# A change to a kernel

A Trainium2 kernel in Tile for eight cores. Each change is traced through the code before it is run; then its result is given, and at the end why.

## The inputs

From the reference program:

~~~python
kernel_name = 'mk_adaln_ffn_d1_seqx_r4_ec64cc'
~~~

The reference program's inputs, by name, type and shape, before any split over the cores:

~~~text
x: bfloat16 [64, 64, 1024]
cond_128: bfloat16 [64, 128]
fside_S_0: bfloat16 [64]
L0_cond_weight: bfloat16 [64, 16, 9]
L0_cond_c_weight: bfloat16 [64, 128]
L0_ffn_gate_w: bfloat16 [1025, 3]
L0_ffn_gate_b: bfloat16 [3]
L0_ffn_w1: bfloat16 [3, 1024, 1024]
L0_ffn_b1: bfloat16 [3, 1024]
L0_ffn_w2: bfloat16 [3, 1024, 1024]
L0_ffn_b2: bfloat16 [3, 1024]
~~~

## The kernel

This version passes the check below. Lines that stand in the diff are not repeated here, as marked.

~~~python
import ml_dtypes
import numpy as np
# ... lines 3 to 9 stand in the diff
F32 = mybir.dt.float32
ALU = mybir.AluOpType
ACT = mybir.ActivationFunctionType
AX = mybir.AxisListType
def input_shard_spec():
# ... lines 15 to 34 stand in the diff
    ph = lambda q: logical_to_physical_core_id(q, arm.node_id_4, trn_type="TRN2")
    return lg % 8, ph(lg), lambda r: ph(lg - lg % 8 + r)
def kernel(tc, ins, outs):
    nc = tc.nc
    x, cond, cbias = ins["x"], ins["cond_128"], ins["fside_S_0"]
    cw, ccw = ins["L0_cond_weight"], ins["L0_cond_c_weight"]
    gw, gb = ins["L0_ffn_gate_w"], ins["L0_ffn_gate_b"]
    w1, b1, w2, b2 = ins["L0_ffn_w1"], ins["L0_ffn_b1"], ins["L0_ffn_w2"], ins["L0_ffn_b2"]
    out = outs[0]
    const_d = nc.inline_tensor(consts(), name="const_c")
    V = nc.vector
    OK = "the indices are computed in range"
    def load_regs(ap, eng, hi):
        return nc.values_load_multi_w_load_instructions(ap, engines=[eng], min_val=0, max_val=hi, skip_runtime_bounds_check_because=OK)[1]
    man = tc.manual_schedule()
    man.__enter__()
    with tc.sbuf_pool(name="cst", bufs=1) as cst, tc.sbuf_pool(name="wk", bufs=2) as wk:
        w1p_cm = tc.sbuf_pool(name="w1p", bufs=1)
# ... lines 53 to 59 stand in the diff
        warm = cst.tile([128, 512], BF, name="warm")
        V.memset(warm[:], 0.0)
        ones = cst.tile([128, 1], F32, name="ones")
        V.memset(ones[:], 1.0)
        V.memset(xp[:, :, 0:4], 0.0)
        V.memset(xp[:, :, 1028:1040], 0.0)
        hush = cst.tile([128, 2], F32, name="hush")
        nc.scalar.activation(hush[:, 0:1], ones[:], ACT.Exp)
        for p in range(4):
            nc.sync.dma_start(out=xp[:, p, 4:1028], in_=x[2 * p:2 * p + 2].rearrange("n c l -> (n c) l"))
        ccn = cst.tile([64, 128], BF, name="ccn")
# ... lines 71 to 97 stand in the diff
            ps0 = pa.tile([128, 4, 512], F32, name="ps0", tag="ps")
            def heat(n):
# ... lines 100 to 109 stand in the diff
            for k in range(9):
                for r in range(4):
                    ps = su[32 * r:32 * r + 32, 0, 64 * k:64 * k + 64] if k < 8 else su[32 * r:32 * r + 32, 1, 0:64]
                    nc.tensor.matmul(ps, wm[:, 8 - k].rearrange("o c i -> o (c i)"), ident[0:64, 0:64], start=True, stop=True, skip_group_check=True, tile_position=(0, 32 * r))
            heat(4)
# ... lines 115 to 124 stand in the diff
                    s0, s1 = max(0, u - 8), min(7, u)
                    for r in range(4):
                        nc.tensor.matmul(
# ... lines 128 to 263 stand in the diff
            for e in range(3):
# ... lines 265 to 304 stand in the diff
            V.tensor_tensor(out=lg[:], in0=lg[:], in1=bc3(mx[:]), op=ALU.subtract)
            nc.scalar.activation(E[:], lg[:], ACT.Exp)
            nc.scalar.activation(hush[:, 1:2], ones[:], ACT.Tanh)
        def gates_2():
            sc = cst.tile([128, 4, 8], F32, name="sc")
            c = lambda i: sc[:, :, i:i + 1]
            e = lambda i: E[:, :, i:i + 1]
            V.tensor_tensor(out=c(1), in0=e(0), in1=e(1), op=ALU.max)
            V.tensor_tensor(out=c(0), in0=e(0), in1=e(1), op=ALU.min)
            V.tensor_reduce(out=c(3), in_=E[:], op=ALU.add, axis=AX.X)
            V.tensor_tensor(out=c(2), in0=c(1), in1=e(2), op=ALU.min)
            V.tensor_tensor(out=c(4), in0=c(1), in1=e(2), op=ALU.max)
            V.reciprocal(c(3), c(3))
            V.tensor_tensor(out=c(5), in0=c(0), in1=c(2), op=ALU.max)
            V.tensor_tensor(out=sc[:, :, 4:6], in0=sc[:, :, 4:6], in1=c(3).to_broadcast([128, 4, 2]), op=ALU.mult)
# ... lines 320 to 369 stand in the diff
                c = C[:, p, k, e:e + 1]
# ... lines 371 to 377 stand in the diff
                    b = o()
                    V.tensor_tensor(out=b[:], in0=t[:], in1=a[:], op=ALU.add)
                else:
                    nc.scalar.activation(t[:], zb[:], ACT.Tanh if e == 0 else ACT.Gelu)
                    b = o()
                    if n:
                        V.scalar_tensor_tensor(out=b[:], in0=t[:], scalar=c, in1=a[:], op0=ALU.mult, op1=ALU.add)
                    else:
                        V.tensor_scalar(out=b[:], in0=t[:], scalar1=c, scalar2=None, op0=ALU.mult)
                a = b
            at[u] = a
        def l1_tr(u):
            hf, p, k = u
            tp = pz.tile([128, 4, 128], BF, name="tp")
            for j in range(4):
                nc.tensor.transpose(tp[:, j, :], at[u][:, 128 * j:128 * j + 128], ident[:])
            nc.scalar.copy(actT[p, k][:, 4 * hf:4 * hf + 4, :], tp[:])
        xbs = {}
        def xbias(p, exs=(0, 1, 2)):
            if 0 in exs:
# ... lines 398 to 412 stand in the diff
                l1_act(units[0])
            else:
                l1_bias(u)
# ... lines 416 to 486 stand in the diff
~~~

## The check

Each version is built for the chip and then run in the instruction-level simulator with its race detector on. The run must end, and the outputs must be finite and agree with the reference within bounds. A version can fail by a data race, a semaphore race, a deadlock, NaN or inf, wrong values, a read of memory that it has not written, or a refusal by the build. The simulator fills memory that was never written with NaN and refuses most reads of bytes that still belong to an earlier tile. Tile gives a tile its slot at its first write; tiles of one tag take their slots in the order in which the code first writes them, while other ready work may be reordered; a deadlock over slots is found when the kernel is built. The race detector takes semaphore waits and drains, with what follows from them, as order. Queue order serves between TensorE's matmuls and transposes, except in the row-tile case below; on another engine it does not order a compute instruction's write after an earlier compute instruction's read, whatever the distance. It also counts as data races, when nothing orders them, two engines on one PSUM bank and 32-partition quadrant, reads included; two matmuls from different row tiles of one tiling mode into one bank and quadrant; and two Pool instructions in which different Q7 cores both read or both write the same 16 partitions, the cores being counted from each operand's start partition. A wait on an engine's compute instruction covers its earlier compute instructions. Most reads of SBUF or PSUM bytes last written under another tensor's name are refused, padding included.

## Change 1, to the kernel above

~~~diff
--- before.py
+++ after.py
@@ -3,7 +3,6 @@
 from concourse import mybir, bass
 from concourse.libnrt import TRN2_NUM_CORES_PER_NODE as NODE, PhysicalAddress, get_dma_mask_from_physical, logical_to_physical_core_id
 from concourse.kernels.custom_comms.operand import DstId, remote_transfer
-from concourse.kernels.custom_comms.mesh import tile_mesh_allgather_device
 I32 = mybir.dt.int32
 ET = mybir.EngineType
 BF = mybir.dt.bfloat16
@@ -15,20 +14,16 @@
     ax = ("core_a", "core_b", "hbm")
     return {"x": (ax, None, None), "cond_128": (ax, None)}
 def consts():
-    c = np.zeros((128, 192), np.float32)
+    c = np.zeros((128, 160), np.float32)
     c[:, 0:128] = np.eye(128)
-    k = c[:, 128:]
-    k[:, 0:8] = np.arange(8)
-    k[:8, 8:16] = np.triu(np.ones((8, 8)), 1)
-    k[:, 16:24] = 1
-    k[:, 24:33] = [0, 0, 0, 2, 2, 2, 1, 1, 1]
-    k[:8, 33] = np.arange(8)
-    k[:, 34] = np.arange(128) % 64
-    k[:, 35:38] = np.arange(3)
-    k[:, 38:46] = [2, 2, 4, 4, 6, 6, 8, 8]
-    k[:, 46:50] = [1, 3, 5, 7]
-    k[:, 56] = np.arange(128) // 16 % 2 == 0
-    k[:, 57] = np.arange(128) // 16 % 2 == 1
+    k, q = c[:, 128:], np.arange(128)
+    k[:, 0] = q // 16 % 2 == 0
+    k[:, 1] = q // 16 % 2 == 1
+    k[:, 2] = (q % 32 >= 4) & (q % 32 < 8)
+    k[:, 3] = (q % 32 < 4) * 1.0 - k[:, 2]
+    k[:, 4:8] = (q % 32 < 8)[:, None] & (q[:, None] % 4 == np.arange(4))
+    k[:8, 8:16] = np.eye(8)
+    k[:, 16:22] = [2, 2, 2, 1, 1, 1]
     return c.astype(ml_dtypes.bfloat16)
 def cores(arm):
     lg = arm.logical % NODE
@@ -53,7 +48,7 @@
         w1p = w1p_cm.__enter__()
         wn = cst.tile([64, 16, 9], BF, name="wn")
         nc.sync.dma_start(out=wn[:], in_=cw[:, :, :])
-        cb = cst.tile([128, 192], BF, name="cb")
+        cb = cst.tile([128, 160], BF, name="cb")
         nc.sync.dma_start(out=cb[:], in_=const_d[:])
         ident = cb[:, 0:128]
         xp = cst.tile([128, 4, 1040], BF, name="xp", tag="xp")
@@ -71,27 +66,23 @@
         nc.gpsimd.dma_start(out=ccn[:], in_=ccw[:, :])
         cn = cst.tile([8, 128], BF, name="cn")
         nc.gpsimd.dma_start(out=cn[:], in_=cond[:, :])
-        biasb = cst.tile([128, 64], BF, name="biasb")
-        nc.gpsimd.dma_start(out=biasb[:], in_=cbias[:].unsqueeze(0).to_broadcast([128, 64]))
+        biasb = cst.tile([1, 64], BF, name="biasb")
+        nc.gpsimd.dma_start(out=biasb[:], in_=cbias[:].unsqueeze(0))
         gwm = cst.tile([128, 8, 3], BF, name="gwm")
         nc.gpsimd.dma_start(out=gwm[:], in_=gw[0:1024, :].rearrange("(m s) e -> m s e", s=8))
         gwl = cst.tile([128, 3], BF, name="gwl")
         nc.gpsimd.dma_start(out=gwl[:], in_=gw[1024:1025, :].to_broadcast([128, 3]))
         gbb = cst.tile([128, 3], BF, name="gbb")
         nc.gpsimd.dma_start(out=gbb[:], in_=gb[:].unsqueeze(0).to_broadcast([128, 3]))
-        W1 = []
-        for hf in range(2):
-            W1.append(w1p.tile([128, 3, 8, 512], BF, name=f"w1_{hf}"))
-            for e in range(3):
-                nc.sync.dma_start(out=W1[hf][:, e], in_=w1[e, :, 512 * hf:512 * hf + 512].rearrange("(m s) f -> m s f", s=8))
-            if hf == 0:
-                b1b = cst.tile([128, 3, 1024], BF, name="b1b")
-                nc.sync.dma_start(out=b1b[:], in_=b1[:, :].unsqueeze(0).to_broadcast([128, 3, 1024]))
-        hT = cst.tile([128, 8, 8, 64], BF, name="hT", tag="hT")
+        W1 = [w1p.tile([128, 3, 8, 512], BF, name=f"w1_{hf}") for hf in range(2)]
+        def load_w1(hf, e):
+            nc.sync.dma_start(out=W1[hf][:, e], in_=w1[e, :, 512 * hf:512 * hf + 512].rearrange("(m s) f -> m s f", s=8))
+        for e in range(3):
+            load_w1(0, e)
+        load_w1(1, 0)
+        hT = w1p.tile([128, 8, 8, 64], BF, name="hT")
         h0lo = cst.tile([128, 8, 8], BF, name="h0lo")
-        h0f = cst.tile([128, 8, 8], F32, name="h0f")
         A = cst.tile([128, 8, 2], F32, name="A")
-        ctxb = cst.tile([128, 8, 64], F32, name="ctxb")
         wr = cst.tile([128, 9, 64], BF, name="wr")
         with tc.psum_pool(name="pa", bufs=2) as pa:
             su = pa.tile([128, 4, 512], F32, name="su", tag="ps")
@@ -100,10 +91,10 @@
                 for _ in range(n):
                     nc.tensor.matmul(ps0[:, 3, :], warm[:, 0:128], warm[:], start=True, stop=True)
             wm = cst.tile([64, 9, 2, 16], BF, name="wm")
-            ck = cst.tile([128, 64], F32, name="ck")
-            V.tensor_copy(ck[:], cb[:, 128:192])
+            ck = cst.tile([128, 32], F32, name="ck")
+            V.tensor_copy(ck[:], cb[:, 128:160])
             for c in range(2):
-                V.tensor_scalar(out=wm[:, :, c, :], in0=wn[:].rearrange("o i k -> o k i"), scalar1=ck[0:64, 56 + c:57 + c], scalar2=None, op0=ALU.mult)
+                V.tensor_scalar(out=wm[:, :, c, :], in0=wn[:].rearrange("o i k -> o k i"), scalar1=ck[0:64, c:c + 1], scalar2=None, op0=ALU.mult)
             heat(8)
             nc.tensor.matmul(su[:, 2, 0:64], ccn[:], ident[0:64, 0:64], start=True, stop=True)
             nc.tensor.matmul(su[:, 2, 64:72], cn[:], ident[0:8, 0:8], start=True, stop=True)
@@ -115,10 +106,28 @@
             V.tensor_copy(wr[:, 0:5, :], su[:, 0, 0:320].rearrange("p (k c) -> p k c", c=64))
             nc.scalar.copy(wr[:, 5:8, :], su[:, 0, 320:512].rearrange("p (k c) -> p k c", c=64))
             nc.scalar.copy(wr[:, 8, :], su[:, 1, 0:64])
-            cwT = cst.tile([128, 72], BF, name="cwT")
-            V.tensor_copy(cwT[:], su[:, 2, 0:72])
-            cTb = cst.tile([128, 8, 128], BF, name="cTb", tag="at00")
-            V.tensor_copy(cTb[:], cwT[:, 64:72].unsqueeze(2).to_broadcast([128, 8, 128]))
+            ones32 = cst.tile([1, 32], BF, name="ones32")
+            V.memset(ones32[:], 1.0)
+            cTr = cst.tile([128, 2, 32], BF, name="cTr")
+            V.memset(cTr[:], 0.0)
+            cwT = cst.tile([128, 64], BF, name="cwT")
+            V.tensor_copy(cwT[:], su[:, 2, 0:64])
+            for g in range(2):
+                V.tensor_copy(cTr[:, :, 4 * g:4 * g + 4], su[:, 2, 64:72].rearrange("m (p i) -> m i p", i=2))
+            sel = cst.tile([128, 4, 128], BF, name="sel")
+            V.tensor_copy(sel[:], cb[:, 132:136].unsqueeze(2).to_broadcast([128, 4, 128]))
+            for r in range(4):
+                cx = su[32 * r:32 * r + 32, 3, 0:32]
+                co = slice(32 * (r % 2), 32 * (r % 2) + 32)
+                nc.tensor.matmul(cx, cTr[:, r // 2, :], cwT[:, co], start=True, stop=False, skip_group_check=True, tile_position=(0, 32 * r))
+                nc.tensor.matmul(cx, ones32[:], biasb[:, co], start=False, stop=True, skip_group_check=True, tile_position=(0, 32 * r))
+            chi = cst.tile([128, 32], BF, name="chi")
+            clo = cst.tile([128, 32], F32, name="clo")
+            ctx = cst.tile([128, 8, 32], BF, name="ctx")
+            V.tensor_copy(chi[:], su[:, 3, 0:32])
+            V.tensor_scalar(out=clo[:], in0=su[:, 3, 0:32], scalar1=ck[:, 2:3], scalar2=None, op0=ALU.mult)
+            V.scalar_tensor_tensor(out=ctx[:], in0=chi[:].unsqueeze(1).to_broadcast([128, 8, 32]), scalar=ck[:, 3:4],
+                                   in1=clo[:].unsqueeze(1).to_broadcast([128, 8, 32]), op0=ALU.mult, op1=ALU.add)
             for p in range(4):
                 ps = pa.tile([128, 4, 512], F32, name="ps") if p else ps0
                 for u in range(16):
@@ -128,136 +137,86 @@
                             ps[:, r, s0 * 32:(s1 + 1) * 32],
                             xp[32 * r:32 * r + 32, p, u:u + 1017:8],
                             wr[32 * r:32 * r + 32, 8 - u + s0:8 - u + s1 + 1, 32 * (r % 2):32 * (r % 2) + 32],
-                            start=(u == 0), stop=(u == 15), skip_group_check=True)
-                if p == 0:
-                    for n in range(8):
-                        nc.tensor.matmul(su[:, 3, 64 * n:64 * n + 64], cTb[:, n, :], cwT[:, 0:64], start=True, stop=True)
-                    V.tensor_tensor(out=ctxb[:], in0=su[:, 3, :].rearrange("p (n c) -> p n c", n=8), in1=biasb[:].unsqueeze(1).to_broadcast([128, 8, 64]), op=ALU.add)
-                nc.scalar.copy(h0f[:, 2 * p:2 * p + 2, :], ps[:, 0:4:2, 0:256:32])
+                            start=(u == 0), stop=False, skip_group_check=True)
+                for r in range(4):
+                    nc.tensor.matmul(ps[:, r, 0:256], sel[32 * r:32 * r + 32, p, :], ctx[32 * r:32 * r + 32].rearrange("j s c -> j (s c)"), start=False, stop=True, skip_group_check=True)
                 for n2 in range(2):
                     n = 2 * p + n2
-                    pv = ps[:, 2 * n2:2 * n2 + 2, 0:256].rearrange("p h (s c) -> p h s c", c=32)
-                    V.tensor_tensor(out=hT[:, :, n, :].rearrange("p s (h c) -> p h s c", h=2), in0=pv,
-                                    in1=ctxb[:, n, :].rearrange("p (h c) -> p h c", h=2).unsqueeze(2).to_broadcast([128, 2, 8, 32]), op=ALU.add)
+                    V.tensor_copy(hT[:, :, n, :].rearrange("p s (h c) -> p h s c", h=2), ps[:, 2 * n2:2 * n2 + 2, 0:256].rearrange("p h (s c) -> p h s c", c=32))
                     if n < 7:
                         junk = wk.tile([128, 8, 64], BF, name="junk", tag="t", bufs=3)
                         nc.scalar.activation(junk[:, :, 0:19], hT[:, :, n, 0:19], ACT.Abs, accum_out=A[:, n, 0:1])
                         nc.scalar.activation(junk[:, :, 19:64], hT[:, :, n, 19:64], ACT.Abs, accum_out=A[:, n, 1:2])
-            V.tensor_tensor(out=h0f[:], in0=h0f[:], in1=ctxb[:, :, 0:1].to_broadcast([128, 8, 8]), op=ALU.add)
-            V.tensor_tensor(out=h0lo[:], in0=h0f[:], in1=hT[:, :, :, 0].rearrange("p s n -> p n s"), op=ALU.subtract)
+                V.tensor_tensor(out=h0lo[:, 2 * p:2 * p + 2, :], in0=ps[:, 0:4:2, 0:256:32], in1=hT[:, :, 2 * p:2 * p + 2, 0].rearrange("p s n -> p n s"), op=ALU.subtract)
             V.tensor_reduce(out=A[:, 7, 0:1], in_=hT[:, :, 7, 0:19], op=ALU.add, axis=AX.XY, apply_absolute_value=True)
             V.tensor_reduce(out=A[:, 7, 1:2], in_=hT[:, :, 7, 19:64], op=ALU.add, axis=AX.XY, apply_absolute_value=True)
-        hs = cst.tile([128, 8, 8, 64], BF, name="hs")
-        info = cst.tile([8, 16], F32, name="info")
-        infb = cst.tile([8, 18], BF, name="infb")
-        ir = cst.tile([1, 3, 8], I32, name="ir")
-        ohx = cst.tile([8, 8, 64], BF, name="ohx")
-        with tc.psum_pool(name="pb", bufs=1) as pb:
-            g0 = pb.tile([8, 3], F32, name="g0")
+        pz_cm = tc.psum_pool(name="pz", bufs=2)
+        pz = pz_cm.__enter__()
+        gt = pz.tile([128, 512], F32, name="gt", bufs=1)
+        g0, gs, rows = gt[0:8, 0:3], gt[0:8, 8:10], gt[0:1, 16:32].rearrange("a (b k) -> a b k", k=2)
+        glog, ginf = gt[:, 32:44].rearrange("t (p e) -> t p e", p=4), gt[:, 64:104].rearrange("t (p e) -> t p e", p=4)
+        for s in range(8):
+            nc.tensor.matmul(g0, hT[:, s, :, 0], gwm[:, s, :], start=(s == 0), stop=False, skip_group_check=True)
+        for s in range(8):
+            nc.tensor.matmul(g0, h0lo[:, :, s], gwm[:, s, :], start=False, stop=(s == 7), skip_group_check=True)
+        for j in range(2):
+            nc.tensor.matmul(gs[:, j:j + 1], A[:, :, j], ones[:], start=True, stop=True, skip_group_check=True)
+        for p in range(4):
             for s in range(8):
-                nc.tensor.matmul(g0[:], hT[:, s, :, 0], gwm[:, s, :], start=(s == 0), stop=False)
-            for s in range(8):
-                nc.tensor.matmul(g0[:], h0lo[:, :, s], gwm[:, s, :], start=False, stop=(s == 7))
-            gs = pb.tile([8, 2], F32, name="gs")
-            for j in range(2):
-                nc.tensor.matmul(gs[:, j:j + 1], A[:, :, j], ones[:], start=True, stop=True)
-            hot = pb.tile([128, 512], F32, name="hot")
-            def heat2(n):
-                for _ in range(n):
-                    nc.tensor.matmul(hot[:], warm[:, 0:128], warm[:], start=True, stop=True)
-            heat2(5)
-            iota, tri, one8 = ck[0:8, 0:8], ck[0:8, 8:16], ck[0:8, 16:24]
-            L = cst.tile([8, 3], F32, name="L")
-            d = cst.tile([8, 8], F32, name="d")
-            B = cst.tile([8, 3], F32, name="B")
-            M = cst.tile([8, 3], F32, name="M")
-            H = cst.tile([8, 2, 4], F32, name="H")
-            od = cst.tile([8, 2, 3, 8], F32, name="od")
-            Lo = cst.tile([8, 3], F32, name="Lo")
-            V.memset(B[:], 0.0)
-            V.memset(M[:, 0:1], 6.0)
-            V.memset(M[:, 2:3], 7.0)
-            V.memset(H[:], 0.0)
-            V.memset(od[:], 0.0)
-            V.memset(Lo[:], 0.0)
-            V.tensor_copy(infb[:, 17:18], ck[0:8, 33:34])
-            V.tensor_tensor(out=L[:], in0=g0[:], in1=gbb[0:8, :], op=ALU.add)
-            V.tensor_scalar(out=d[:, 0:1], in0=gs[:, 0:1], scalar1=1.0 / (19 * 1024), scalar2=1e-8, op0=ALU.mult, op1=ALU.add)
-            V.tensor_scalar(out=d[:, 1:2], in0=gs[:, 1:2], scalar1=1.0 / (45 * 1024), scalar2=None, op0=ALU.mult)
-            V.tensor_scalar(out=L[:], in0=L[:], scalar1=d[:, 0:1], scalar2=None, op0=ALU.mult)
-            V.reciprocal(d[:, 2:3], d[:, 0:1])
-            V.scalar_tensor_tensor(out=L[:], in0=gwl[0:8, :], scalar=d[:, 1:2], in1=L[:], op0=ALU.mult, op1=ALU.add)
-            V.tensor_tensor(out=info[:, 0:1], in0=d[:, 1:2], in1=d[:, 2:3], op=ALU.mult)
-            Q = cst.tile([8, 3, 2], F32, name="Q")
-            L0 = L[:, 0:1].to_broadcast([8, 2])
-            V.tensor_tensor(out=Q[:, 0, :], in0=L0, in1=L[:, 1:3], op=ALU.is_ge)
-            V.tensor_tensor(out=Q[:, 1:3, 0], in0=L0, in1=L[:, 1:3], op=ALU.is_lt)
-            V.tensor_tensor(out=Q[:, 1, 1:2], in0=L[:, 1:2], in1=L[:, 2:3], op=ALU.is_ge)
-            V.tensor_tensor(out=Q[:, 2, 1:2], in0=L[:, 1:2], in1=L[:, 2:3], op=ALU.is_lt)
-            W = cst.tile([8, 3], F32, name="W")
-            V.tensor_tensor(out=W[:], in0=Q[:, :, 0], in1=Q[:, :, 1], op=ALU.add)
-            V.tensor_tensor(out=info[:, 1:10].rearrange("b (k e) -> b k e", k=3), in0=W[:].unsqueeze(1).to_broadcast([8, 3, 3]),
-                            in1=ck[0:8, 24:33].rearrange("b (k e) -> b k e", k=3), op=ALU.is_equal)
-            X = info[:, 1:4]
-            RC = pb.tile([8, 2, 3], F32, name="RC")
-            nc.tensor.matmul(RC[:, 1, :], one8, X, start=True, stop=True)
-            nc.tensor.matmul(RC[:, 0, :], tri, X, start=True, stop=True)
-            heat2(6)
-            V.tensor_copy(Lo[:, 1:2], X[:, 0:1])
-            V.tensor_scalar(out=Lo[:, 0:1], in0=X[:, 0:1], scalar1=-1.0, scalar2=1.0, op0=ALU.mult, op1=ALU.add)
-            lf = cst.tile([8, 3], F32, name="lf")
-            lx = cst.tile([8, 3], F32, name="lx")
-            t0 = cst.tile([8, 3], F32, name="t0")
-            t1 = cst.tile([8, 3], F32, name="t1")
-            V.tensor_tensor(out=od[:, 0], in0=RC[:, 1, :].unsqueeze(2).to_broadcast([8, 3, 8]), in1=ck[0:8, 38:46].unsqueeze(1).to_broadcast([8, 3, 8]), op=ALU.is_ge)
-            V.tensor_tensor(out=od[:, 1, :, 0:4], in0=RC[:, 1, :].unsqueeze(2).to_broadcast([8, 3, 4]), in1=ck[0:8, 46:50].unsqueeze(1).to_broadcast([8, 3, 4]), op=ALU.is_equal)
-            V.tensor_reduce(out=H[:, :, 1:4], in_=od[:], op=ALU.add, axis=AX.X)
-            V.tensor_tensor(out=lf[:], in0=RC[:, 0, :], in1=H[:, 0, 1:4], op=ALU.is_equal)
-            V.tensor_tensor(out=B[:, 1:3], in0=H[:, 0, 0:2], in1=H[:, 0, 1:3], op=ALU.add)
-            V.tensor_scalar(out=M[:, 1:2], in0=H[:, 1, 1:2], scalar1=6.0, scalar2=None, op0=ALU.add)
-            V.tensor_tensor(out=lx[:], in0=X, in1=lf[:], op=ALU.mult)
-            V.tensor_tensor(out=t0[:], in0=RC[:, 0, :], in1=B[:], op=ALU.add)
-            V.tensor_tensor(out=lf[:], in0=lf[:], in1=M[:], op=ALU.mult)
-            V.scalar_tensor_tensor(out=t1[:], in0=H[:, 1, 1:4], scalar=1.0, in1=Lo[:], op0=ALU.subtract, op1=ALU.add)
-            V.tensor_reduce(out=d[:, 3:4], in_=lx[:], op=ALU.add, axis=AX.X)
-            V.tensor_tensor(out=t0[:], in0=t0[:], in1=lf[:], op=ALU.max)
-            V.tensor_scalar(out=t1[:], in0=t1[:], scalar1=-1.0, scalar2=None, op0=ALU.mult)
-            V.tensor_tensor(out=t0[:], in0=t0[:], in1=X, op=ALU.mult)
-            S = info[:, 10:16].rearrange("b (k e) -> b k e", k=2)
-            V.scalar_tensor_tensor(out=S[:, 0, :], in0=t1[:], scalar=d[:, 3:4], in1=Lo[:], op0=ALU.mult, op1=ALU.add)
-            V.tensor_reduce(out=d[:, 4:5], in_=t0[:], op=ALU.add, axis=AX.X)
-            V.tensor_tensor(out=t1[:], in0=X, in1=S[:, 0, :], op=ALU.add)
-            oh = cst.tile([8, 2, 8], F32, name="oh")
-            V.tensor_scalar(out=oh[:, 0, :], in0=iota, scalar1=d[:, 4:5], scalar2=None, op0=ALU.is_equal)
-            V.tensor_scalar(out=oh[:, 1, :], in0=iota, scalar1=d[:, 4:5], scalar2=2.0, op0=ALU.is_equal, op1=ALU.mult)
-            V.tensor_scalar(out=S[:, 1, :], in0=t1[:], scalar1=-1.0, scalar2=1.0, op0=ALU.mult, op1=ALU.add)
-            rows = pb.tile([1, 3, 8], F32, name="rows")
-            nc.tensor.matmul(rows[:, 0, :], ck[0:8, 33:34], oh[:, 0, :], start=True, stop=True)
+                nc.tensor.matmul(glog[:, p, :], hT[:, s, 2 * p:2 * p + 2, :].rearrange("m n c -> m (n c)"), gwm[:, s, :], start=(s == 0), stop=(s == 7), skip_group_check=True)
+        hot = pz.tile([128, 512], F32, name="z", bufs=3)
+        def heat2(n):
+            for _ in range(n):
+                nc.tensor.matmul(hot[:], warm[:, 0:128], warm[:], start=True, stop=True)
+        L = cst.tile([8, 3], F32, name="L")
+        d = cst.tile([8, 4], F32, name="d")
+        m = cst.tile([8, 2], F32, name="m")
+        S = cst.tile([8, 2], F32, name="S")
+        ir = cst.tile([1, 8, 2], I32, name="ir")
+        V.tensor_tensor(out=L[:], in0=g0, in1=gbb[0:8, :], op=ALU.add)
+        V.tensor_scalar(out=d[:, 0:1], in0=gs[:, 0:1], scalar1=1.0 / (19 * 1024), scalar2=1e-8, op0=ALU.mult, op1=ALU.add)
+        V.tensor_scalar(out=d[:, 1:2], in0=gs[:, 1:2], scalar1=1.0 / (45 * 1024), scalar2=None, op0=ALU.mult)
+        V.tensor_scalar(out=L[:], in0=L[:], scalar1=d[:, 0:1], scalar2=None, op0=ALU.mult)
+        V.scalar_tensor_tensor(out=L[:], in0=gwl[0:8, :], scalar=d[:, 1:2], in1=L[:], op0=ALU.mult, op1=ALU.add)
+        V.tensor_tensor(out=m[:, 0:1], in0=L[:, 0:1], in1=L[:, 1:2], op=ALU.min)
+        V.tensor_tensor(out=m[:, 1:2], in0=L[:, 1:2], in1=L[:, 2:3], op=ALU.min)
+        V.tensor_tensor(out=S[:, 0:1], in0=L[:, 0:1], in1=m[:, 1:2], op=ALU.is_lt)
+        V.tensor_tensor(out=S[:, 1:2], in0=m[:, 0:1], in1=L[:, 2:3], op=ALU.is_lt)
+        heat2(8)
+        for k in range(2):
+            nc.tensor.matmul(rows[:, :, k], S[:, k:k + 1], ck[0:8, 8:16], start=True, stop=True, skip_group_check=True)
+        heat2(4)
+        V.tensor_copy(ir[:], rows)
+        regs = lambda eng: [r for b in (0, 2) for r in load_regs(ir[0:1, b:(2 if b == 0 else 8), :].rearrange("a b k -> a (b k)"), eng, 1)]
+        re, rs = regs(ET.PE), regs(ET.SP)
+        inf = cst.tile([8, 10], F32, name="inf")
+        infb = cst.tile([8, 10], BF, name="infb")
+        Q = cst.tile([8, 3, 2], F32, name="Q")
+        W = cst.tile([8, 3], F32, name="W")
+        oc = cst.tile([8, 8, 64], BF, name="oc")
+        V.tensor_copy(oc[:], cb[0:8, 136:144].unsqueeze(2).to_broadcast([8, 8, 64]))
+        L0 = L[:, 0:1].to_broadcast([8, 2])
+        V.tensor_tensor(out=Q[:, 0, :], in0=L0, in1=L[:, 1:3], op=ALU.is_ge)
+        V.tensor_tensor(out=Q[:, 1:3, 0], in0=L0, in1=L[:, 1:3], op=ALU.is_lt)
+        V.tensor_tensor(out=Q[:, 1, 1:2], in0=L[:, 1:2], in1=L[:, 2:3], op=ALU.is_ge)
+        V.tensor_tensor(out=Q[:, 2, 1:2], in0=L[:, 1:2], in1=L[:, 2:3], op=ALU.is_lt)
+        V.reciprocal(d[:, 2:3], d[:, 0:1])
+        V.tensor_tensor(out=W[:], in0=Q[:, :, 0], in1=Q[:, :, 1], op=ALU.add)
+        V.tensor_tensor(out=inf[:, 0:1], in0=d[:, 1:2], in1=d[:, 2:3], op=ALU.mult)
+        V.tensor_tensor(out=inf[:, 2:8].rearrange("b (k e) -> b k e", k=2), in0=W[:].unsqueeze(1).to_broadcast([8, 2, 3]),
+                        in1=ck[0:8, 16:22].rearrange("b (k e) -> b k e", k=2), op=ALU.is_equal)
+        V.tensor_scalar(out=inf[:, 8:10], in0=W[:, 0:3:2], scalar1=0.0, scalar2=None, op0=ALU.is_equal)
+        V.tensor_copy(infb[:], inf[:])
+        V.tensor_tensor(out=infb[:, 1:2], in0=inf[:, 0:1], in1=infb[:, 0:1], op=ALU.subtract)
+        one = lambda ap: ap.rearrange("m a f -> m (a f)")
+        b1m = cst.tile([128, 4, 2, 1024], BF, name="b1m")
+        b2b = cst.tile([128, 3, 1024], BF, name="b2b")
+        for p in range(4):
             for k in range(2):
-                for e in range(1, 3):
-                    nc.tensor.matmul(rows[:, 1 + k, :], S[:, k, e:e + 1], oh[:, e - 1, :], start=(e == 1), stop=(e == 2))
-            heat2(3)
-            V.tensor_copy(ir[:], rows[:])
-            rn = load_regs(ir[0:1, 0, :], ET.DVE, 7)
-            for q in range(8):
-                V.tensor_copy(hs[:, :, q, :], hT[:, :, bass.ds(rn[q], 1), :].rearrange("m s n c -> m s (n c)"))
-            re = load_regs(ir[0:1, 1:3, :].rearrange("a k b -> a (k b)"), ET.PE, 2)
-            rd = load_regs(ir[0:1, 1:3, :].rearrange("a k b -> a (k b)"), ET.DVE, 2)
-            rs = load_regs(ir[0:1, 0, :], ET.SP, 7)
-            sa, sb = load_regs(ir[0:1, 2, 6:8], ET.SP, 2)
-            V.tensor_copy(infb[:, 0:16], info[:])
-            V.tensor_tensor(out=infb[:, 16:17], in0=info[:, 0:1], in1=infb[:, 0:1], op=ALU.subtract)
-            V.tensor_copy(ohx[:], oh[:, 0, :].unsqueeze(2).to_broadcast([8, 8, 64]))
-        lhs = lambda p, s: hs[:, s, 2 * p:2 * p + 2, :].rearrange("m n c -> m (n c)")
-        one = lambda ap: ap.rearrange("m a f -> m (a f)")
-        b1m = cst.tile([128, 1024], BF, name="b1m")
-        for h, r in ((0, sa), (1, sb)):
-            nc.sync.dma_start(out=b1m[64 * h:64 * h + 64, :], in_=b1[bass.ds(r, 1), :].to_broadcast([64, 1024]))
-        w1x = []
-        def load_w1x(hf):
-            w1x.append(w1p.tile([128, 8, 512], BF, name=f"w1x{hf}", tag="w1x"))
-            nc.sync.dma_start(out=w1x[hf][:], in_=w1[bass.ds(sb, 1), :, 512 * hf:512 * hf + 512].rearrange("a (m s) f -> m (a s) f", s=8))
-        load_w1x(0)
+                for i in range(2):
+                    nc.sync.dma_start(out=b1m[64 * i:64 * i + 64, p, k, :], in_=b1[k:k + 2, :][bass.ds(rs[2 * (2 * p + i) + k], 1), :].to_broadcast([64, 1024]))
+            if p < 2:
+                load_w1(1, 1 + p)
         W2 = []
         def load_w2(dh):
             W2.append(cst.tile([128, 3, 8, 512], BF, name=f"w2_{dh}"))
@@ -265,40 +224,23 @@
                 nc.sync.dma_start(out=W2[dh][:, e], in_=w2[e, :, 512 * dh:512 * dh + 512].rearrange("(j p) d -> p j d", p=128))
         load_w2(0)
         load_w2(1)
-        xr, w2x = [], []
-        b2b = cst.tile([128, 3, 1024], BF, name="b2b")
-        def load_rest():
-            nc.sync.dma_start(out=b2b[:], in_=b2[:, :].unsqueeze(0).to_broadcast([128, 3, 1024]))
-            for p in range(4):
-                xr.append(wk.tile([128, 1024], BF, name="xr", bufs=4))
-                for h in range(2):
-                    nc.sync.dma_start(out=xr[p][64 * h:64 * h + 64, :], in_=x[bass.ds(rs[2 * p + h], 1)].rearrange("n c l -> (n c) l"))
-            for dh, (tag, w) in enumerate((("hT", 512), ("xp", 520))):
-                w2x.append(cst.tile([128, 8, w], BF, name=f"w2x{dh}", tag=tag))
-                nc.sync.dma_start(out=w2x[dh][:, :, 0:512], in_=w2[bass.ds(sb, 1), :, 512 * dh:512 * dh + 512].rearrange("a (j p) d -> p (a j) d", p=128))
+        nc.sync.dma_start(out=b2b[:], in_=b2[:, :].unsqueeze(0).to_broadcast([128, 3, 1024]))
         K = cst.tile([128, 4, 3], F32, name="K")
         C = cst.tile([128, 4, 2, 3], F32, name="C")
-        C2 = cst.tile([128, 4, 2], F32, name="C2")
-        ti = cst.tile([128, 4, 18], F32, name="ti")
-        rowf = cst.tile([128, 4], F32, name="rowf")
-        def gates_mm(pz):
-            gt = pz.tile([128, 4, 32], F32, name="gt", bufs=1)
+        C2 = cst.tile([128, 4], F32, name="C2")
+        ti = cst.tile([128, 4, 10], F32, name="ti")
+        def gates_mm():
             for p in range(4):
-                oc = ohx[:, 2 * p:2 * p + 2, :].rearrange("b i c -> b (i c)")
-                nc.tensor.matmul(gt[:, p, 0:18], oc, infb[:], start=True, stop=True)
-                for s in range(8):
-                    nc.tensor.matmul(gt[:, p, 20:23], lhs(p, s), gwm[:, s, :], start=(s == 0), stop=(s == 7))
-            return gt
+                nc.tensor.matmul(ginf[:, p, :], oc[:, 2 * p:2 * p + 2, :].rearrange("b i c -> b (i c)"), infb[:], start=True, stop=True, skip_group_check=True)
         lg = cst.tile([128, 4, 3], F32, name="lg")
         t3 = cst.tile([128, 4, 3], F32, name="t3")
         mx = cst.tile([128, 4, 1], F32, name="mx")
         E = cst.tile([128, 4, 3], F32, name="E")
         bc3 = lambda a: a.to_broadcast([128, 4, 3])
-        def gates_1(gt):
-            V.tensor_copy(ti[:], gt[:, :, 0:18])
-            V.tensor_tensor(out=lg[:], in0=gt[:, :, 20:23], in1=gbb[:].unsqueeze(1).to_broadcast([128, 4, 3]), op=ALU.add)
-            V.scalar_tensor_tensor(out=rowf[:], in0=gt[:, :, 17], scalar=64.0, in1=ck[:, 34:35].to_broadcast([128, 4]), op0=ALU.mult, op1=ALU.add)
-            V.tensor_tensor(out=ti[:, :, 0:1], in0=ti[:, :, 0:1], in1=ti[:, :, 16:17], op=ALU.add)
+        def gates_1():
+            V.tensor_copy(ti[:], ginf)
+            V.tensor_tensor(out=lg[:], in0=glog, in1=gbb[:].unsqueeze(1).to_broadcast([128, 4, 3]), op=ALU.add)
+            V.tensor_tensor(out=ti[:, :, 0:1], in0=ti[:, :, 0:1], in1=ti[:, :, 1:2], op=ALU.add)
             V.tensor_tensor(out=t3[:], in0=gwl[:].unsqueeze(1).to_broadcast([128, 4, 3]), in1=bc3(ti[:, :, 0:1]), op=ALU.mult)
             V.tensor_tensor(out=lg[:], in0=lg[:], in1=t3[:], op=ALU.add)
             V.tensor_reduce(out=mx[:], in_=lg[:], op=ALU.max, axis=AX.X)
@@ -320,50 +262,34 @@
             V.scalar_tensor_tensor(out=c(6), in0=c(4), scalar=1e-8, in1=c(5), op0=ALU.add, op1=ALU.add)
             V.reciprocal(c(6), c(6))
             V.tensor_tensor(out=sc[:, :, 4:6], in0=sc[:, :, 4:6], in1=c(6).to_broadcast([128, 4, 2]), op=ALU.mult)
-            V.tensor_tensor(out=K[:], in0=ti[:, :, 4:7], in1=bc3(c(4)), op=ALU.mult)
-            V.tensor_tensor(out=t3[:], in0=ti[:, :, 7:10], in1=bc3(c(5)), op=ALU.mult)
+            V.tensor_tensor(out=K[:], in0=ti[:, :, 2:5], in1=bc3(c(4)), op=ALU.mult)
+            V.tensor_tensor(out=t3[:], in0=ti[:, :, 5:8], in1=bc3(c(5)), op=ALU.mult)
             V.tensor_tensor(out=K[:], in0=K[:], in1=t3[:], op=ALU.add)
-            V.tensor_tensor(out=C[:], in0=ti[:, :, 10:16].rearrange("t p (k e) -> t p k e", k=2), in1=K[:].unsqueeze(2).to_broadcast([128, 4, 2, 3]), op=ALU.mult)
-            V.tensor_scalar(out=C2[:], in0=C[:, :, :, 2], scalar1=0.5, scalar2=None, op0=ALU.mult)
-        every = cst.tile([128, 8, 4], F32, name="every")
-        rowi = cst.tile([128, 8, 4], I32, name="rowi")
-        rowj = cst.tile([128, 2, 2, 8], I32, name="rowj")
-        rowl = cst.tile([128, 3, 4], I32, name="rowl")
-        def share_rows():
-            tile_mesh_allgather_device(tc, every[:], rowf[:], "R p f -> S p R f", replica_groups=[list(range(8))])
-        def row_index():
-            for r in range(8):
-                V.tensor_scalar(out=rowi[:, r, :], in0=every[:, r, :], scalar1=512.0 * r, scalar2=None, op0=ALU.add)
-            V.tensor_copy(rowl[:], rowi[:, 5:8, :])
-            for dh in range(2):
-                V.tensor_scalar(out=rowj[:, dh], in0=rowi[:, :, 2:4].rearrange("t r p -> t p r"), scalar1=2.0, scalar2=float(dh), op0=ALU.mult, op1=ALU.add)
+            V.tensor_copy(C[:, :, 0, 0], K[:, :, 0])
+            V.tensor_copy(C[:, :, 1, 2], K[:, :, 2])
+            V.tensor_tensor(out=C[:, :, :, 1], in0=ti[:, :, 8:10], in1=K[:, :, 1:2].to_broadcast([128, 4, 2]), op=ALU.mult)
+            V.tensor_scalar(out=C2[:], in0=K[:, :, 2], scalar1=0.5, scalar2=None, op0=ALU.mult)
         actT = {(p, k): cst.tile([128, 8, 128], BF, name=f"at{p}{k}", tag=f"at{p}{k}") for p in range(4) for k in range(2)}
         units = [(hf, p, k) for hf in range(2) for p in range(4) for k in range(2)]
         zt, at = {}, {}
-        pz_cm = tc.psum_pool(name="pz", bufs=2)
-        pz = pz_cm.__enter__()
         def l1_mm(u):
             hf, p, k = u
             z = zt[u] = pz.tile([128, 512], F32, name="z", bufs=3)
-            for s in range(8):
-                st = dict(start=(s == 0), stop=(s == 7))
-                if (p, k) == (3, 1):
-                    st["skip_group_check"] = True
-                    nc.tensor.matmul(z[0:64, :], hs[:, s, 6, :], one(W1[hf][:, bass.ds(re[8 + 6], 1), s, :]), **st)
-                    nc.tensor.matmul(z[64:128, :], hs[:, s, 7, :], w1x[hf][:, s, :], **st)
-                else:
-                    nc.tensor.matmul(z[:], lhs(p, s), one(W1[hf][:, bass.ds(re[8 * k + 2 * p], 1), s, :]), **st)
+            for arm in tc.Switch({ET.PE: re[2 * (2 * p + 1) + k]}, 2):
+                for s in range(8):
+                    st = dict(start=(s == 0), stop=(s == 7), skip_group_check=True)
+                    nc.tensor.matmul(z[0:64, :], hT[:, s, 2 * p, :], one(W1[hf][:, k:k + 2][:, bass.ds(re[2 * (2 * p) + k], 1), s, :]), **st)
+                    nc.tensor.matmul(z[64:128, :], hT[:, s, 2 * p + 1, :], W1[hf][:, k + arm, s, :], **st)
         zbs = {}
         def l1_bias(u):
             hf, p, k = u
             f = slice(512 * hf, 512 * hf + 512)
             zb = zbs[u] = wk.tile([128, 512], F32, name="zb", bufs=4)
-            bias = b1m[:, f] if (p, k) == (3, 1) else one(b1b[:, bass.ds(rd[8 * k + 2 * p], 1), f])
-            V.tensor_tensor(out=zb[:], in0=zt[u][:], in1=bias, op=ALU.add)
+            V.tensor_tensor(out=zb[:], in0=zt[u][:], in1=b1m[:, p, k, f], op=ALU.add)
         def l1_act(u):
             hf, p, k = u
             zb = zbs[u]
-            use = {0: (0, 1), 1: (1, 2)}[k] if p < 3 else (0, 1, 2)
+            use = ((0, 1), (1, 2))[k]
             a = None
             for n, e in enumerate(use):
                 t = wk.tile([128, 512], BF, name="t", tag="t", bufs=3)
@@ -371,7 +297,7 @@
                 last = n == len(use) - 1
                 o = lambda: wk.tile([128, 512], BF, name="af", bufs=LAG + 2) if last else wk.tile([128, 512], BF, name="a", bufs=2)
                 if e == 2:
-                    c2 = C2[:, p, k:k + 1]
+                    c2 = C2[:, p:p + 1]
                     nc.scalar.activation(t[:], zb[:], ACT.Tanh, scale=0.5)
                     V.tensor_scalar(out=t[:], in0=t[:], scalar1=c2, scalar2=c2, op0=ALU.mult, op1=ALU.add)
                     V.tensor_tensor(out=t[:], in0=t[:], in1=zb[:], op=ALU.mult)
@@ -398,15 +324,14 @@
                 xbs[p] = wk.tile([128, 1024], F32, name="xb")
             xb = xbs[p]
             for ex in exs:
-                V.scalar_tensor_tensor(out=xb[:], in0=b2b[:, ex], scalar=K[:, p, ex:ex + 1], in1=xr[p][:] if ex == 0 else xb[:], op0=ALU.mult, op1=ALU.add)
+                V.scalar_tensor_tensor(out=xb[:], in0=b2b[:, ex], scalar=K[:, p, ex:ex + 1], in1=xp[:, p, 4:1028] if ex == 0 else xb[:], op0=ALU.mult, op1=ALU.add)
         LAG = 4
         for i, u in enumerate(units):
             l1_mm(u)
             if i == 0:
-                gt = gates_mm(pz)
+                gates_mm()
                 l1_bias(u)
-                gates_1(gt)
-                share_rows()
+                gates_1()
             elif i == 1:
                 l1_bias(u)
                 gates_2()
@@ -416,71 +341,52 @@
                 l1_act(units[i - 1])
                 if i >= 13:
                     xbias(0, (i - 13,))
-            if i == 7:
-                load_w1x(1)
-                load_rest()
             if i >= LAG:
                 l1_tr(units[i - LAG])
         l1_act(units[-1])
-        row_index()
         w1p_cm.__exit__(None, None, None)
         man.__exit__(None, None, None)
         man = tc.manual_schedule(engines={ET.PE, ET.DVE, ET.Activation, ET.Pool})
         man.__enter__()
-        chunks = [(0, 0, 1024), (1, 0, 1024), (2, 0, 512), (2, 512, 512), (3, 0, 512), (3, 512, 512)]
+        whole = out[:, :, :].rearrange("n c l -> (n c) l").rearrange("(q p t) l -> t q p l", q=8, p=4)
+        pieces = [(p, lo, 512) for p in range(3) for lo in (0, 512)] + [(3, 0, 512), (3, 512, 256), (3, 768, 256)]
         with tc.sbuf_pool(name="rvp", bufs=1) as rvp:
-            rv = [[rvp.tile([128, n], BF, name=f"rv{i}_{r}") for r in range(1, 8)] for i, (p, lo, n) in enumerate(chunks)]
-            with tc.collective(replica_groups=[list(range(8))], shared_outs=[t[:] for l in rv for t in l], sems=len(chunks)) as cc:
+            rv = [rvp.tile([128, 7, n], BF, name=f"rv{p}_{lo}") for p, lo, n in pieces]
+            with tc.collective(replica_groups=[list(range(8))], shared_outs=[t[:] for t in rv], sems=len(pieces)) as cc:
                 def send(i, src):
-                    p, lo, n = chunks[i]
+                    p, lo, n = pieces[i]
                     for arm in tc.SwitchCoreId([ET.Pool, ET.SP], n=4 * NODE):
                         r, ps, of = cores(arm)
                         if r:
                             pa = PhysicalAddress.from_phys(of(0))
                             cc.remote_dma_fused([remote_transfer(dst_ids=[DstId(rid=pa.rid, pnc=pa.pnc)], dma_engine_mask=get_dma_mask_from_physical(ps, of(0)),
-                                                                 remote_sem=cc.sems[i].sem, src=src, dst=rv[i][r - 1][:])])
-                        else:
-                            if i == 0:
-                                cc.wait_entry_barrier(synchronizes=[src])
-                            total = sum(bin(get_dma_mask_from_physical(of(q), ps)).count("1") for q in range(1, 8))
-                            cc.wait_inc(cc.sems[i], total, acquire=[t[:] for t in rv[i]])
-                            dst = out[:, :, :].rearrange("n c l -> (n c) l") if n == 1024 else out[:, :, :].rearrange("n c (h l) -> (n c h) l", h=2)
-                            for q in range(8):
-                                if q < 5:
-                                    ix = rowi[:, q, p:p + 1] if n == 1024 else rowj[:, lo // 512, p - 2, q:q + 1]
-                                    w = nc.gpsimd.indirect_dma_start(dst[:], bass.IndirectOffsetOnAxis(ap=ix, axis=0), rv[i][q - 1][:] if q else src, None)
-                                    mark(w)
-                            for q in range(5, 8):
-                                for h in range(2):
-                                    mark(nc.sync.dma_start(out=out[:, :, lo:lo + n].rearrange("n c l -> (n c) l")[bass.ds(rr[h][(q - 5) * 4 + p], 64), :], in_=rv[i][q - 1][64 * h:64 * h + 64, :]))
+                                                                 remote_sem=cc.sems[i].sem, src=src, dst=rv[i][:, r - 1, :])])
+                            continue
+                        if i == 0:
+                            cc.wait_entry_barrier(synchronizes=[src])
+                        mark(nc.sync.dma_start(out=whole[:, 0, p, lo:lo + n], in_=src))
+                        cc.wait_inc(cc.sems[i], sum(bin(get_dma_mask_from_physical(of(q), ps)).count("1") for q in range(1, 8)), acquire=[rv[i][:]])
+                        mark(nc.sync.dma_start(out=whole[:, 1:8, p, lo:lo + n], in_=rv[i][:]))
                 def mark(w):
                     tc.add_to_no_dep_group("rows", w.ins)
                     tc.declare_no_dep(w.ins, group="rows", reason="each rank, position and half writes rows of its own")
-                rr = [load_regs(rowl[64 * h:64 * h + 1, :, :].rearrange("a q p -> a (q p)"), ET.SP, 4096 - 64) for h in range(2)]
                 late = list(units[-LAG:])
-                for p in range(4):
-                    xb = xbs[p]
-                    ob = wk.tile([128, 1024], BF, name="ob")
-                    for dh in range(2):
-                        sl = slice(512 * dh, 512 * dh + 512)
-                        o = pz.tile([128, 512], F32, name="o")
-                        for j in range(8):
-                            nc.tensor.matmul(o[:], actT[p, 0][:, j, :], one(W2[dh][:, bass.ds(re[2 * p], 1), j, :]), start=(j == 0), stop=False, skip_group_check=True)
-                        for j in range(8):
-                            st = dict(start=False, stop=(j == 7), skip_group_check=True)
-                            if p < 3:
-                                nc.tensor.matmul(o[:], actT[p, 1][:, j, :], one(W2[dh][:, bass.ds(re[8 + 2 * p], 1), j, :]), **st)
-                            else:
-                                nc.tensor.matmul(o[0:64, :], actT[p, 1][:, j, 0:64], one(W2[dh][:, bass.ds(re[8 + 6], 1), j, :]), **st)
-                                nc.tensor.matmul(o[64:128, :], actT[p, 1][:, j, 64:128], w2x[dh][:, j, 0:512], **st)
-                        if late:
-                            l1_tr(late.pop(0))
-                        V.tensor_tensor(out=ob[:, sl], in0=o[:], in1=xb[:, sl], op=ALU.add)
-                        if p >= 2:
-                            send(2 * p - 2 + dh, ob[:, sl])
-                    if p < 2:
-                        send(p, ob[:])
-                    if p < 3:
+                for i, (p, lo, n) in enumerate(pieces):
+                    if lo == 0:
+                        ob = wk.tile([128, 1024], BF, name="ob")
+                    o = pz.tile([128, 512], F32, name="o")[:, 0:n]
+                    dh, w = lo // 512, slice(lo % 512, lo % 512 + n)
+                    for k in range(2):
+                        for arm in tc.Switch({ET.PE: re[2 * (2 * p + 1) + k]}, 2):
+                            for j in range(8):
+                                st = dict(start=(k == j == 0), stop=(k == 1 and j == 7), skip_group_check=True)
+                                nc.tensor.matmul(o[0:64, :], actT[p, k][:, j, 0:64], one(W2[dh][:, k:k + 2][:, bass.ds(re[2 * (2 * p) + k], 1), j, w]), **st)
+                                nc.tensor.matmul(o[64:128, :], actT[p, k][:, j, 64:128], W2[dh][:, k + arm, j, w], **st)
+                    if late:
+                        l1_tr(late.pop(0))
+                    V.tensor_tensor(out=ob[:, lo:lo + n], in0=o, in1=xbs[p][:, lo:lo + n], op=ALU.add)
+                    send(i, ob[:, lo:lo + n])
+                    if lo + n == 1024 and p < 3:
                         xbias(p + 1)
         pz_cm.__exit__(None, None, None)
     man.__exit__(None, None, None)
~~~

### Trace

1. The hunks, in order.
 - Import of the mesh allgather goes.
 - `consts()` becomes [128,160]. `ck` cols 0-1 are parity, 2-3 hi/lo masks, 4:8 selection, 8:16 an 8x8 identity, 16:22 the ranks.
 - `biasb` shrinks to [1,64]. `hT` moves to `w1p`. `W1[1]` experts 1 and 2 load later.
 - The conditioning context is built as `ctx` from `su` bank 3 and added by PE through `sel`.
 - `pz` opens early. `gt` (one bank) holds g0, gs, rows, glog and ginf.
 - The sort over batches goes; `S`, `ir` and 16 registers each on PE and SP replace it. `inf`/`infb` become [8,10].
 - `b1m` is [128,4,2,1024]. `C`, `C2` and `ti` change shape.
 - `l1_mm` and layer 2 use `tc.Switch` on PE.
 - Output uses 8 pieces, `rv` tiles [128,7,n] and plain DMAs.

2. Context matmuls. `cTr[:, i, 4g+p]` is cond of batch 2p+i, for g=0,1, and the rest is memset to 0. For r=0: `cx` is partitions 0-31 of `su` bank 3, K=128, start; then K=1 with `ones32` and `biasb[:, co]`, accumulating. For r=3: partitions 96-127, i=1, columns 32:64. Each r has its own quadrant, so a start clears only its own group's bits. All of them use row position 0. Bank 3 of `su` has no other writer in the printed lines, and `heat` writes bank 3 of `ps0`.

3. Are rows 8-31 harmful? They hold only the bias. `ck[:,2]` and `ck[:,3]` are 0 there, so `ctx` is 0. Rows 0-3 give chi, rows 4-7 give value minus chi. `sel` sums j=p and j=p+4, the hi and lo parts of batch 2p+r//2. This is correct. `scalar_tensor_tensor` has SBUF inputs all starting at partition 0.

4. Row tiles. `sel[32 * r:32 * r + 32, p, :]` into `ps[:, r, 0:256]` uses row tile r, the same as the convolution into that bank. u=0 starts with columns 0:32, u=7 covers 0:256, u=15 covers s=7 only, then the context adds over 256 columns already written. Between these two, no bank of `ps` sees two row tiles. p=1 takes the `su` slot; every `su` reader is traced earlier, so no slot cycle arises.

5. `hT`/`h0lo`. The copy has [128,2,8,32] on both sides. `h0lo` takes banks 0 and 2 at stride 32, [128,2,8], against `hT` rearranged to [128,2,8]. Only one PSUM input is used, and DVE alone reads `ps` now.

6. `gt` bank. Columns are 0:3, 8:10, 16:32, 32:44 and 64:104, all disjoint. Could a start spoil an open group? The g0 group of 16 ends before gs; each glog p runs s=0..7 to its stop; rows and ginf are single matmuls. The Trainium skill's PSUM page says `first_mm` clears bits and not data, so completed sums remain. DVE reads of the bank against later PE writes are serialised by bank tracking. PSUM count: gt 1 + z 3 + tp 2 + o 2 = 8 banks (`hot` uses tag z).

7. Routing. S0 = L0 < min(L1,L2); S1 = min(L0,L1) < L2. Drop 0 gives experts (1,2); drop 1 gives (0,2); drop 2 gives (0,1); so expert is k+S_k. `ir` is [1,8,2]; registers 0-3 come from batches 0-1 and 4-15 from 2-7, so index 2b+k holds. `W1[hf][:, k:k+2]` with 0/1 stays inside 3 experts. The last unit, p=3, k=1, uses registers 13 and 15.

8. `inf`. It is `cst.tile([8, 10], F32, name="inf")`, a new name with no memset. Its writers are: `inf[:, 0:1]` (product of d columns), `inf[:, 2:8]` (`is_equal`), `inf[:, 8:10]` (`W[:, 0:3:2]` equal 0). Then `V.tensor_copy(infb[:], inf[:])` reads columns 0 to 9. Who writes column 1? The hunk that defines `inf` and uses it is printed whole, and no line does. The old code copied `info[:, 0:16]` with 0, 1:10 and 10:16 all written, so this gap is new.

9. Does a later line close it? `V.tensor_tensor(out=infb[:, 1:2], ...)` overwrites the destination column afterwards, so the ginf matmul would take finite numbers. The source read is not undone: four bytes on each of 8 partitions are read before any write, on every schedule and every core. They hold the NaN fill, or bytes of an earlier tile if the place was reused. The value does not reach the output, but the read itself is a listed failure.

10. Coefficients. `C[:, :, 0, 0]`, `C[:, :, 1, 2]` and `C[:, :, :, 1]` are written; `use` reads (0,1) for k=0 and (1,2) for k=1, so the two unwritten entries are not read. A dropped expert has K=0. `ti` cols 8:10 choose the slot of expert 1. `ti[0]` adds the lo column 1.

11. `Switch`. z[0:64] and z[64:128] are different column quadrants, so starts at s=0 do not disturb each other. Only PE instructions are inside. The internals of `Switch` are not printed; nothing visible breaks.

12. Space and output. `w1p` is 2×24576+8192 = 57344 bytes; `rvp` is 7 pieces×7168 + 2×3584 = 57344, as before. In `cst`/`wk`, `hs`, `xr`, `b1b` and `ctxb` leave, about 24 KiB, against about 14 KiB more for `b1m`. `whole[:, 1:8, p, lo:lo + n]` is [128,7,n], matching `rv[i]`, behind the `wait_inc` with its acquire; the row blocks are disjoint.

13. Weighing. The only fault found is certain on every schedule: column 1 of `inf` is read unwritten by the copy into `infb`. It may surface as NaN on the way, but the cause is a read of memory never written. The remaining doubt is whether a harmless moved NaN is tolerated, as the column is overwritten before use. The forecast is a refusal of the unwritten read.

Verdict before the run: it reads memory that it has not written, or goes out of bounds (chance of passing: 22 in 100).

### Result

The version read memory that it had not written, or went out of bounds.

~~~text
concourse.bass_interp.WorkerFailure: Worker process crashed during simulation: 1 (exit code 1), 2 (exit code 1), 3 (exit code 1), 4 (exit code 1), 5 (exit code 1), 6 (exit code 1), 7 (exit code 1), 8 (exit code 1)
Worker 1 raised RuntimeError: Attempt to read data for sbuf tensor inf_694 (id: 45) accessed memory that's partially uninitialized
(The other workers' errors are in this exception's `raised`, and on stderr.)
~~~

## Trying a fix

Step 8 found this fault: `inf_694` is its `inf`, and "partially uninitialized" is column 1, four bytes on each of 8 partitions, read by `V.tensor_copy(infb[:], inf[:])`. A repair must write that column before the copy; filling only it keeps the single copy and the layout.

~~~diff
--- before.py
+++ after.py
@@ -191,4 +191,5 @@
         re, rs = regs(ET.PE), regs(ET.SP)
         inf = cst.tile([8, 10], F32, name="inf")
+        V.memset(inf[:, 1:2], 0.0)
         infb = cst.tile([8, 10], BF, name="infb")
         Q = cst.tile([8, 3, 2], F32, name="Q")
~~~

Columns 0, 1, 2 to 7 and 8 to 9 of `inf` are now all written by the Vector engine before the copy, and Tile orders the copy after them. The low part still replaces column 1 of `infb`, so no value changes and no space is added. The first stop may hide a fault in later code, such as the `Switch` arms, the `K=1` bias matmul or the output pieces; the trace found none there, so a pass is likelier. Chance of passing: 77 in 100.

The patched version passed the check.

The run confirms that a written column 1 ends the refusal, and the check found no second fault behind it; the patched version was not run on a chip. "A repair must write that column before the copy" is false: copying columns 0:1 and 2:10 alone would also do. The patch makes the read a written one, at the price of one small `V.memset` whose value reaches no output; by the code the results on a chip would be the same without it, so it only quiets the check. Nothing of the change is given up.

## Why change 1 failed

The deciding rule comes from the stated check: a `V.tensor_copy` that reads unwritten memory is refused, whether or not its value is used later. Before the change, the copy took `info[:, 0:16]`, and columns 0, 1:10 and 10:16 were all written. By the code a chip would be unharmed (not run): the stray value goes only into a column of `infb` that the following `ALU.subtract` overwrites before `ginf` is computed. Only the checker objects.

The trace in hindsight. Steps 8 and 9 decided it. Step 1 is false in "Output uses 8 pieces": `pieces` has 9, 7 of width 512 and 2 of 256. Step 1 is also false in that `C` changes shape: its line, `C = cst.tile([128, 4, 2, 3], F32, name="C")`, is unchanged, and only `C2` and `ti` do. Neither has a part in the failure. The sizes in step 12 stand: 7×7168 + 2×3584 = 50176 + 7168 = 57344, the old `rv` tiles came to 7×(2×2048 + 4×1024) = 57344 bytes, and the old `w1p` held 2×24576 + 8192 for `w1x`, also 57344. Step 11 rested on the unprinted `Switch`; the patched version passed with it. The first result settles the doubt of step 13: a harmless moved value is still refused.

To carry over. Before any read of a whole packed tile, list the column ranges written earlier and check that they cover every column it reads, also a column whose value is overwritten or dropped afterwards, such as one reserved for a value computed later in the copy.
